# Causal masking of the diagonal blocks in the attention phase: moved from an additive mask matmul before the exponential to a GpSimd select after it

A Trainium2 kernel in raw Bass, reviewed for correctness before it was run.

## The reference

~~~python
import numpy as np
import jax
import jax.numpy as jnp
def _softmax(x, axis=-1):
    return jax.nn.softmax(x, axis=axis)
def _gelu(x):
    return jax.nn.gelu(x, approximate=True)
def _silu(x):
    return jax.nn.silu(x)
def _sigmoid(x):
    return jax.nn.sigmoid(x)
def _layernorm(x, axis=-1, eps=1e-05):
    m = jnp.mean(x, axis=axis, keepdims=True)
    v = jnp.var(x, axis=axis, keepdims=True)
    return (x - m) / jnp.sqrt(v + eps)
def _scatter_add(tgt, idx, src, axis=0):
    return tgt.at[idx].add(src)
def _segment_sum(src, seg, n):
    return jax.ops.segment_sum(src, seg, n)
kernel_name = 'mk_adaln_d1_jaxref_r4_58890e'
def setup_inputs(seed: int=0):
    np.random.seed(seed)
    _w = jnp.asarray
    def _L0_attn_setup():
        import jax, jax.numpy as jnp
        import numpy as np
        B, T, EMB, HEADS = (4, 512, 256, 16)
        CHUNK = EMB // HEADS
        key = jax.random.key(seed)
        kx, kq, kk, kv, ku = jax.random.split(key, 5)
        s = CHUNK ** (-0.5)
        return {'x': jax.random.normal(kx, (B, T, EMB), jnp.float32), 'Wq': jax.random.normal(kq, (CHUNK, CHUNK), jnp.float32) * s, 'Wk': jax.random.normal(kk, (CHUNK, CHUNK), jnp.float32) * s, 'Wv': jax.random.normal(kv, (CHUNK, CHUNK), jnp.float32) * s, 'Wu': jax.random.normal(ku, (EMB, EMB), jnp.float32) * EMB ** (-0.5), 'bu': jnp.zeros((EMB,), jnp.float32)}
    _L0_attn_in = _L0_attn_setup()
    def _L0_ffn_setup():
        import jax, jax.numpy as jnp
        import numpy as np
        E = 16
        K = 4
        NG = 4
        TG = 2
        SCALE = 2.5
        NORM_TOPK = True
        H = 256
        I = 128
        SH_I = I * 2
        B, S = (2, 512)
        key = jax.random.key(seed)
        ks = jax.random.split(key, 9)
        def w(k, shape, fan_in):
            return jax.random.normal(k, shape, jnp.float32) * (1.0 / np.sqrt(fan_in))
        return {'hidden_states': jax.random.normal(ks[0], (B, S, H), jnp.float32), 'gate_w': w(ks[1], (E, H), H), 'gate_bias': jnp.zeros((E,), jnp.float32), 'Wg': w(ks[2], (E, I, H), H), 'Wu': w(ks[3], (E, I, H), H), 'Wd': w(ks[4], (E, H, I), I), 'Ws_g': w(ks[5], (SH_I, H), H), 'Ws_u': w(ks[6], (SH_I, H), H), 'Ws_d': w(ks[7], (H, SH_I), SH_I)}
    _L0_ffn_in = _L0_ffn_setup()
    _L0_c = _w((lambda *s: np.random.randn(*s).astype(np.float32) * 0.05)(1, 256))
    _L0_wmod = _w((lambda *s: np.random.randn(*s).astype(np.float32) * 0.05)(256, 6 * 256) * 256 ** (-0.5))
    _d = {'L0_attn_x': _L0_attn_in['x'], 'L0_attn_Wq': _L0_attn_in['Wq'], 'L0_attn_Wk': _L0_attn_in['Wk'], 'L0_attn_Wv': _L0_attn_in['Wv'], 'L0_attn_Wu': _L0_attn_in['Wu'], 'L0_attn_bu': _L0_attn_in['bu'], 'L0_ffn_gate_w': _L0_ffn_in['gate_w'], 'L0_ffn_gate_bias': _L0_ffn_in['gate_bias'], 'L0_ffn_Wg': _L0_ffn_in['Wg'], 'L0_ffn_Wu': _L0_ffn_in['Wu'], 'L0_ffn_Wd': _L0_ffn_in['Wd'], 'L0_ffn_Ws_g': _L0_ffn_in['Ws_g'], 'L0_ffn_Ws_u': _L0_ffn_in['Ws_u'], 'L0_ffn_Ws_d': _L0_ffn_in['Ws_d'], 'L0_c': _L0_c, 'L0_wmod': _L0_wmod}
    _x0 = _d['L0_attn_x']
    _d['L0_attn_x'] = jax.random.normal(jax.random.fold_in(jax.random.key(seed), 1), (1, 4096, 256), dtype=_x0.dtype)
    del _x0
    return _d
def reference(L0_attn_x, L0_attn_Wq, L0_attn_Wk, L0_attn_Wv, L0_attn_Wu, L0_attn_bu, L0_ffn_gate_w, L0_ffn_gate_bias, L0_ffn_Wg, L0_ffn_Wu, L0_ffn_Wd, L0_ffn_Ws_g, L0_ffn_Ws_u, L0_ffn_Ws_d, L0_c, L0_wmod):
    def _L0_attn_ref(x, Wq, Wk, Wv, Wu, bu):
        import jax, jax.numpy as jnp
        import numpy as np
        B, T, EMB, HEADS = (4, 512, 256, 16)
        CHUNK = EMB // HEADS
        b, t, d = x.shape
        h = HEADS
        c = d // h
        xh = x.reshape(b, t, h, c)
        scale = d ** (-0.25)
        q = jnp.einsum('bthc,oc->btho', xh, Wq) * scale
        k = jnp.einsum('bthc,oc->btho', xh, Wk) * scale
        v = jnp.einsum('bthc,oc->btho', xh, Wv)
        scores = jnp.einsum('bihc,bjhc->bhij', q, k)
        i = jnp.arange(t)[:, None]
        j = jnp.arange(t)[None, :]
        scores = jnp.where(j > i, -jnp.inf, scores)
        attn = jax.nn.softmax(scores, axis=-1)
        y = jnp.einsum('bhij,bjhc->bihc', attn, v).reshape(b, t, d)
        return y @ Wu.T + bu
    def _L0_ffn_ref(hidden_states, gate_w, gate_bias, Wg, Wu, Wd, Ws_g, Ws_u, Ws_d):
        import jax, jax.numpy as jnp
        import numpy as np
        E = 16
        K = 4
        NG = 4
        TG = 2
        SCALE = 2.5
        NORM_TOPK = True
        H = 256
        I = 128
        SH_I = I * 2
        B, S = (2, 512)
        x = hidden_states
        b, s, h = x.shape
        n = b * s
        xf = x.reshape(n, h)
        logits = xf @ gate_w.T
        scores = jax.nn.sigmoid(logits)
        sfc = scores + gate_bias
        epg = E // NG
        grp = sfc.reshape(n, NG, epg)
        g_scores = jax.lax.top_k(grp, 2)[0].sum(-1)
        _, gidx = jax.lax.top_k(g_scores, TG)
        gmask = jax.nn.one_hot(gidx, NG, dtype=sfc.dtype).sum(1)
        emask = jnp.repeat(gmask, epg, axis=1)
        masked = jnp.where(emask > 0, sfc, -jnp.inf)
        _, topk_idx = jax.lax.top_k(masked, K)
        topk_w = jnp.take_along_axis(scores, topk_idx, axis=1)
        if K > 1 and NORM_TOPK:
            topk_w = topk_w / (topk_w.sum(-1, keepdims=True) + 1e-20)
        topk_w = topk_w * SCALE
        cw = (jax.nn.one_hot(topk_idx, E, dtype=topk_w.dtype) * topk_w[..., None]).sum(1)
        hg = jnp.einsum('nh,eih->nei', xf, Wg)
        hu = jnp.einsum('nh,eih->nei', xf, Wu)
        act = jax.nn.silu(hg) * hu
        y = jnp.einsum('nei,ne,ehi->nh', act, cw, Wd)
        shared = jax.nn.silu(xf @ Ws_g.T) * (xf @ Ws_u.T) @ Ws_d.T
        y = y + shared
        return (x + y.reshape(b, s, h)).astype(hidden_states.dtype)
    x = L0_attn_x
    mod = (_silu(L0_c) @ L0_wmod).reshape(L0_c.shape[0], 6, 1, -1)
    sa, ca, ga, sb, cb, gb = (mod[:, 0], mod[:, 1], mod[:, 2], mod[:, 3], mod[:, 4], mod[:, 5])
    ga = (2 * (ga >= 0) - 1) * jnp.maximum(jnp.abs(ga), 0.25)
    gb = (2 * (gb >= 0) - 1) * jnp.maximum(jnp.abs(gb), 0.25)
    h = _layernorm(x, axis=-1) * (1 + ca) + sa
    x = x + ga * _L0_attn_ref(h, L0_attn_Wq, L0_attn_Wk, L0_attn_Wv, L0_attn_Wu, L0_attn_bu)
    h = _layernorm(x, axis=-1) * (1 + cb) + sb
    x = x + gb * _L0_ffn_ref(h, L0_ffn_gate_w, L0_ffn_gate_bias, L0_ffn_Wg, L0_ffn_Wu, L0_ffn_Wd, L0_ffn_Ws_g, L0_ffn_Ws_u, L0_ffn_Ws_d)
    return x
_drawn_inputs = setup_inputs
def setup_inputs(seed=0):
    import zlib
    import numpy as np
    out = dict(_drawn_inputs(seed))
    spreads = {'L0_attn_bu': (0.0, 0.1), 'L0_ffn_gate_bias': (0.0, 0.1)}
    factors = {}
    for name, (base, spread) in spreads.items():
        noise = np.random.default_rng([zlib.crc32(name.encode()), seed]).standard_normal(out[name].shape)
        drawn = base * np.exp(spread * noise) if base else spread * noise
        out[name] = jnp.asarray(drawn.astype(out[name].dtype))
    for name, factor in factors.items():
        out[name] = (out[name] * factor).astype(out[name].dtype)
    return out
~~~

## The kernel before

This version passed the check below.

Parts that the change does not touch are left out, as marked.

~~~python
from contextlib import ExitStack
import concourse.bass as bass
from concourse import mybir
F32 = mybir.dt.float32
F32R = mybir.dt.float32r
BF16 = mybir.dt.bfloat16
ALU = mybir.AluOpType
ACT = mybir.ActivationFunctionType
AX_X = mybir.AxisListType.X
P = 128
T = 4096
D = 256
H = 16
C = D // H
NS = D // P
NT = T // P
BW = 512
NB = T // BW
TPB = BW // P
EPS = 1e-5
MASKED = -1e30
FLOOR = 0.25
HPAD = H + 1
QPARTS = (0, 0, 0, 1, 1, 2)
KPARTS = (0, 1, 2, 0, 1, 0)
ROWS = C * len(QPARTS)
SROWS = ROWS + 2
E = 16
TOPK = 4
NG = 4
TG = 2
RSCALE = 2.5
I = 128
U = E + 2
WU = 2 * NS * I + D
LEAD = 5
SW = 1
S_SLOTS = 3
ST_SLOTS = 3
M_SLOTS = 4
def prepare(nc, t, d):
    with ExitStack() as ctx:
        def sb(name, shape, dt):
            return ctx.enter_context(nc.sbuf_tensor(name, shape, dt))
        def sem(name):
            return ctx.enter_context(nc.semaphore(name))
        QKR = 4
# ... lines 48 to 67 left out
        tp = [ctx.enter_context(nc.psum_tensor(f"tp{i}", [P, BW], F32)) for i in range(2)]
        qk = [ctx.enter_context(nc.psum_tensor(f"qk{i}", [P, BW], F32)) for i in range(QKR)]
        modp = ctx.enter_context(nc.psum_tensor("modp", [P, BW], F32))
# ... lines 71 to 79 left out
        GT = NT // 4
        chunks = [(b, s, w) for b in range(NB) for s in range(NS) for w in range(2)]
        with nc.Block() as block:
            @block.sync
            def _(sp):
                xv = d["x"].rearrange("a (n p) c -> p (a n) c", p=P)
                sp.dma_start(ccol[:, :], d["c"].rearrange("a (s p) -> p (a s)", p=P),
                             allow_slow_non_contiguous=True).then_inc(s_c, 16)
                sp.dma_start(wmod[:, :, :], d["wmod"].rearrange("(s p) n -> p s n", p=P)).then_inc(s_wm, 16)
                for g in range(4):
                    sp.dma_start(t["x"][:, g * GT:(g + 1) * GT, :], xv[:, g * GT:(g + 1) * GT, :]).then_inc(s_x[g], 16)
                sp.wait_ge(s_const, 1)
                for which in ("qs", "ks"):
                    for k in range(3):
                        sp.dma_start(d[which][k, D:HPAD * C, :], t["qst"][0][0:C, :]).then_inc(s_zero, 16)
                for c, (b, s, w) in enumerate(chunks):
                    sp.wait_ge(s_p3, c + 1)
# ... lines 97 to 102 left out
            def _(pool):
                n = [0]
                def link(ins):
                    n[0] += 1
                    ins.then_inc(s_pool, 1)
                    pool.wait_ge(s_pool, n[0])
                link(pool.memset(t["qst"][0][0:C, :], 0.0))
                pool.memset(half[:, :], -0.5).then_inc(s_const, 1)
                link(pool.memset(t["identf"][:, :], 0.0))
                link(pool.affine_select(out=t["identf"][:, :], in_=t["identf"][:, :], compare_op=ALU.not_equal,
                                        fill=1.0, base=0, pattern=[[-1, P]], channel_multiplier=1))
                link(pool.memset(onb[:, :, :], 1.0))
                link(pool.affine_select(out=onb[:, :, :], in_=onb[:, :, :], compare_op=ALU.is_ge, fill=0.0,
                                        base=0, pattern=[[-C, P // C], [0, C]], channel_multiplier=1))
                link(pool.affine_select(out=onb[:, :, :], in_=onb[:, :, :], compare_op=ALU.is_ge, fill=0.0,
                                        base=C - 1, pattern=[[C, P // C], [0, C]], channel_multiplier=-1))
                link(pool.memset(ones1[:, :], 1.0))
                link(pool.memset(t["maskq"][:, :], 0.0))
                link(pool.affine_select(out=t["maskq"][:, :], in_=t["maskq"][:, :], compare_op=ALU.is_ge,
                                        fill=MASKED, base=0, pattern=[[-1, P]], channel_multiplier=1))
                link(pool.memset(t["maskk"][:, :], 0.0))
                link(pool.affine_select(out=t["maskk"][:, :], in_=t["maskk"][:, :], compare_op=ALU.is_ge,
                                        fill=MASKED, base=0, pattern=[[1, P]], channel_multiplier=-1))
                link(pool.memset(t["v"][:, :, D:HPAD * C], 0.0))
                for i in range(2):
                    link(pool.memset(t["vpad"][i][:, :, C:32], 0.0))
                    link(pool.memset(t["vpad"][i][:, :, C:C + 1], 1.0))
                    link(pool.memset(t["kst"][i][ROWS:P, :], 1.0))
                    link(pool.memset(t["qst"][i][ROWS:P, :], 0.0))
                pool.memset(half[:, :], -0.5).then_inc(s_const, 1)
                pool.wait_ge(s_const, 2)
                def power(g):
                    pool.wait_ge(s_ve, g + 1)
                    c0, c1 = g * GT, (g + 1) * GT
                    pool.tensor_tensor(rstd[:, c0:c1], ve[:, c0:c1], half[:, c0:c1], ALU.pow).then_inc(s_rstd, 1)
                power(0)
                power(1)
                for c, (b, s, w) in enumerate(chunks):
                    pool.wait_ge(s_p2, c + 1)
                    i = c % QKR
                    pool.tensor_tensor(parts[:, i, 2, :], rest[:, i, :], parts[:, i, 1, :],
                                       ALU.subtract).then_inc(s_p3, 1)
                    if c % 4 == 3 and b % 2 == 0 and b // 2 + 2 < 4:
                        power(b // 2 + 2)
            @block.vector
            def _(dve):
# ... lines 149 to 153 left out
                dve.wait_ge(s_const, 2)
                link(dve.tensor_copy(t["identb"][:, :], t["identf"][:, :]))
                dve.wait_ge(s_wr, 16 * 3 * P // C)
                scale = float(D) ** -0.25
# ... lines 158 to 163 left out
                def modulation():
                    dve.wait_ge(s_modp, 1)
                    link(dve.tensor_copy(t["mod"][:, :], modp[:, 0:12]))
                    for j in (1, 4):
                        dve.tensor_scalar(t["mod"][:, 2 * j:2 * j + 2], t["mod"][:, 2 * j:2 * j + 2],
                                          1.0, None, ALU.add).then_inc(s_mod, 1)
                def gates():
                    floor_gate(t["mod"][:, 10:12], gbt)
                    link(dve.tensor_copy(t["gb"][:, :], gbt[:, 0, :]))
                    link(dve.tensor_copy(gtmp[:, 0, :], modp[0:1, 16:16 + D]))
# ... lines 174 to 224 left out
            def _(act):
# ... lines 226 to 232 left out
                def modulated(b):
                    for s in range(NS):
                        act.wait_ge(s_tp, NS * b + s + 1)
                        act.activation(hT[:, b, s, :], tp[s][:, :], ACT.Identity,
                                       scale=t["mod"][:, 2 + s:3 + s], bias=t["mod"][:, s:s + 1]).then_inc(s_hT, 1)
                def part2(c):
                    i = c % QKR
                    act.wait_ge(s_r, c + 1)
                    act.activation(parts[:, i, 1, :], rest[:, i, :], ACT.Copy).then_inc(s_p2, 1)
                modulated(0)
                for c, (b, s, w) in enumerate(chunks):
                    i = c % QKR
                    if c % 4 == 0 and b + 1 < NB:
                        modulated(b + 1)
                    act.wait_ge(s_qk, c + 1)
                    if c >= QKR:
                        act.wait_ge(s_store[i], 16 * (c // QKR))
                    act.activation(parts[:, i, 0, :], qk[i][:, :], ACT.Copy).then_inc(s_p1, 1)
                    if c >= 1:
                        part2(c - 1)
                part2(len(chunks) - 1)
            @block.tensor
            def _(pe):
# ... lines 256 to 276 left out
                turn(0)
                for c, (b, s, w) in enumerate(chunks):
                    if c % 4 == 0:
                        if b + 1 < NB:
                            turn(b + 1)
                        pe.wait_ge(s_hT, 2 * b + 2)
                    if c >= QKR:
                        pe.wait_ge(s_r, c - QKR + 1)
                    pe.matmul(qk[c % QKR][:, :], wbd[:, w, :], hT[:, b, s, :],
                              start=True, stop=True).then_inc(s_qk, 1)
                pe.wait_ge(s_mod, 3)
                pe.matmul(modp[:, :], ones1[:, :], grow[:, :], start=True, stop=True).then_inc(s_bc, 1)
PV_LAG, YO_LAG, MT_LAG = 6, 5, 9
UNITS = [(slot, j, k) for slot in (0, 1) for j in range(NB) for k in range(TPB * (j + 1))]
NU = len(UNITS)
WRAP = 12
def tile_jobs(slot, j):
    jobs = []
    for r in range(TPB):
        keys = (TPB * j + r + 1) * P
        for c in range(-(-keys // (SW * BW))):
            jobs.append((slot, j, r, c, c * SW * BW, min(keys, (c + 1) * SW * BW)))
    return [(x, i == len(jobs) - 1) for i, x in enumerate(jobs)]
def schedule():
    ahead = [job for j in range(LEAD) for job in tile_jobs(0, j)]
    pair = [job for slot, j in [(0, j) for j in range(LEAD, NB)] + [(1, j) for j in range(NB)] +
            [(0, j) for j in range(LEAD)] for job in tile_jobs(slot, j)]
    cost = [x[5] - x[4] + 200 for x, _ in pair]
    events, later, sent = [], [], 0
    def maxima(job, at):
        nonlocal later, sent
        x, last = job
        if last:
            due = [e for _, e in later if e[0] == "MT"][:-(M_SLOTS - 2)]
            events.extend(due)
            later = [(w, e) for w, e in later if e not in due]
        events.append(("S", (sent, x, last)))
        sent += 1
        if last:
            later.append((at + MT_LAG, ("MT", (x[0], x[1]))))
    for i, job in enumerate(ahead):
        maxima(job, -MT_LAG)
        if i % 3 == 2 and i // 3 < NT // 2:
            events.append(("VP", i // 3))
    assert len(ahead) // 3 >= NT // 2
    events.append(("V", 0))
    events += [e for _, e in later]
    later = []
    cut, spent, n = 0, 0, 0
    for s in range(NU + WRAP):
        if s == WRAP:
            cut = len(events)
        if s == NU:
            assert n == len(pair)
            spent, n = 0, 0
        events += [e for at, e in later if at == s]
        later = [(at, e) for at, e in later if at != s]
        slot, j, k = UNITS[s % NU]
        early = [e for _, e in later if k == 0 and e == ("MT", (slot, j))]
        events += early
        later = [(at, e) for at, e in later if e not in early]
        events.append(("ST", (s, slot, j, k)))
        if k == TPB * NB - 1:
            later.append((s + 3, ("FREE", slot)))
        if k == 3 and j == 3:
            later.append((s + 1, ("V", 1 - slot)))
        if s >= WRAP and (s - WRAP) % (NU // 4) == 0:
            events.append(("X", (s - WRAP) // (NU // 4)))
        g = s - PV_LAG
        if g >= 0 and g % TPB == 0:
            slot, j, k = UNITS[g % NU]
            events.append(("PV", (g // TPB, slot, j, k // TPB)))
            if k // TPB == j:
                later += [(s + 1, ("OD", (slot, j))), (s + 1 + YO_LAG, ("YO", (slot, j)))]
        while n < len(pair) and spent <= sum(cost) * (s % NU + 1) / NU:
            maxima(pair[n], s)
            spent += cost[n]
            n += 1
    assert not [e for e in events[:cut] if e[0] in ("YO", "FREE")]
    return events[:cut], events[cut:]
class Ledger:
    def __init__(self, eng, sems):
        self.eng, self.sems = eng, sems
        self.n, self.seen, self.base = {}, {}, {}
    def raised(self, name, by=1):
        self.n[name] = self.n.get(name, 0) + by
        return self.n[name]
    def wait(self, name, mark=None):
        mark = self.n.get(name, 0) if mark is None else mark
        if mark > self.seen.get(name, 0):
            self.seen[name] = mark
            self.eng.wait_ge(self.sems[name], mark - self.base.get(name, 0))
    def settle(self):
        self.eng.drain()
        for name in sorted(self.seen):
            by = self.seen[name] - self.base.get(name, 0)
            if by:
                self.eng.nop().then_inc(self.sems[name], -by)
            self.base[name] = self.seen[name]
    def ahead(self):
        return {name: n - self.base.get(name, 0) for name, n in self.n.items()}
def attend(nc, t, d):
    with ExitStack() as ctx:
        def sb(name, shape, dt):
            return ctx.enter_context(nc.sbuf_tensor(name, shape, dt))
        NP = 8
        prob = sb("prob", [P, NP, BW], F32)
        mx = sb("mx", [P, M_SLOTS, TPB, NB // SW], F32)
        mq = sb("mq", [P, M_SLOTS, TPB], F32)
        nm = sb("nm", [P, M_SLOTS, TPB], F32)
        mt = sb("mt", [P, M_SLOTS, TPB, 2], BF16)
        od = sb("od", [P, 2, BW], F32)
        ys = sb("ys", [P, 2, TPB, C + 1], F32)
        rl = sb("rl", [P, 2, TPB], F32)
        tok = sb("tok", [1, 2], F32)
        S = [ctx.enter_context(nc.psum_tensor(f"S{i}", [P, SW * BW], F32)) for i in range(S_SLOTS)]
        ST = [ctx.enter_context(nc.psum_tensor(f"ST{i}", [P, BW], F32)) for i in range(ST_SLOTS)]
        O = ctx.enter_context(nc.psum_tensor("O", [P, BW], F32))
        M = ctx.enter_context(nc.psum_tensor("M", [P, BW], F32))
        names = ("s_full", "s_read", "s_last_read", "st_full", "exp_done", "pv_done", "od_done", "m_full",
                 "m_split", "mt_full", "m_copied", "y_full", "y_done", "v_full", "dve_chain", "pool_chain",
                 "heads_free", "stack0", "stack1", "y_chain")
        q = {n: ctx.enter_context(nc.semaphore("at_" + n)) for n in names}
        s_vp, s_vc = ctx.enter_context(nc.semaphore("vp_full")), ctx.enter_context(nc.semaphore("v_copied"))
        qst, kst, vpad = t["qst"], t["kst"], t["vpad"]
        prologue, turn = schedule()
        def run(eng, section, over=()):
            def part(events, h):
                section(events, led, h)
                for name in over:
                    led.wait(name)
                led.settle()
            led = Ledger(eng, q)
# ... lines 410 to 415 left out
        LOADED = 16 * (len(QPARTS) + len(KPARTS))
        def load(sp, slot, head):
            row = head * C
            for name, st, parts in (("qs", qst[slot], QPARTS), ("ks", kst[slot], KPARTS)):
                for i, k in enumerate(parts):
                    sp.dma_start(st[i * C:(i + 1) * C, :], d[name][k, bass.ds(row, C), :]
                                 ).then_inc(q[f"stack{slot}"], 16)
        with nc.Block() as block:
# ... lines 424 to 435 left out
            def _(pe):
                read = []
                mrow = {}
                def section(events, led, _):
                    if not read:
                        led.raised("stack0", LOADED)
                        led.wait("stack0")
                    for kind, e in events:
                        if kind == "S":
                            n, (slot, j, r, c, k0, k1), last = e
                            if read and j == 0 and r == 0:
                                led.raised(f"stack{slot}", LOADED)
                                led.wait(f"stack{slot}")
                            if n >= S_SLOTS:
                                led.wait(*read[n - S_SLOTS])
                            src = "s_last_read" if last else "s_read"
                            read.append((src, led.raised(src)))
                            qc = (TPB * j + r) * P
                            for a in range(k0, k1, BW):
                                b = min(a + BW, k1)
                                diag = b == qc + P
                                ins = pe.matmul(S[n % S_SLOTS][:, a - k0:b - k0], qst[slot][0:ROWS, qc:qc + P],
                                                kst[slot][0:ROWS, a:b], start=True, stop=not diag)
                                if diag:
                                    ins = pe.matmul(S[n % S_SLOTS][:, b - P - k0:b - k0], t["identb"][:, :],
                                                    t["maskq"][:, :], start=False, stop=True)
                            ins.then_inc(q["s_full"], 1)
                        elif kind == "VP":
                            if e >= ST_SLOTS:
                                pe.wait_ge(s_vc, e - ST_SLOTS + 1)
                            for i in range(2):
                                n = 2 * e + i
                                for s in range(NS):
                                    ins = pe.matmul(ST[e % ST_SLOTS][:, i * D + s * P:i * D + (s + 1) * P],
                                                    t["h2"][:, n // TPB, s, n % TPB * P:(n % TPB + 1) * P],
                                                    t["wbd"][:, 2, :], start=True, stop=True)
                            ins.then_inc(s_vp, 1)
                        elif kind == "MT":
                            slot, j = e
                            led.raised("mt_full")
                            led.wait("mt_full")
                            led.wait("m_copied")
                            led.wait("y_done")
                            for i in range(TPB):
                                ins = pe.matmul(M[ROWS:SROWS, i * P:(i + 1) * P], mt[:, j % M_SLOTS, i, :],
                                                t["identb"][:, :], start=True, stop=True)
                            ins.then_inc(q["m_split"], 1)
                            mrow[e] = led.raised("m_copied")
                        elif kind == "ST":
                            s, slot, j, k = e
                            if k == 0:
                                led.wait("m_copied", mrow[(slot, j)])
                            if s == 0:
                                pe.wait_ge(s_vc, NT // 2)
                            led.wait("exp_done", s - ST_SLOTS + 1)
                            c0 = max(0, k - TPB * j) * P
                            diag = k >= TPB * j
                            q0 = j * BW
                            ins = pe.matmul(ST[s % ST_SLOTS][:, c0:BW], kst[slot][0:SROWS, k * P:(k + 1) * P],
                                            qst[slot][0:SROWS, q0 + c0:q0 + BW], start=True, stop=not diag)
                            if diag:
                                ins = pe.matmul(ST[s % ST_SLOTS][:, c0:c0 + P], t["identb"][:, :],
                                                t["maskk"][:, :], start=False, stop=True)
                            ins.then_inc(q["st_full"], 1)
                            led.raised("exp_done")
                        elif kind == "PV":
                            g, slot, j, G = e
                            if G == 0:
                                led.wait("od_done")
                                if j == 0:
                                    led.raised("v_full")
                                    led.wait("v_full")
                            led.wait("exp_done", TPB * (g + 1))
                            for r in range(TPB):
                                k = TPB * G + r
                                c0 = r * P if G == j else 0
                                row = 32 * r if j else 0
                                ins = pe.matmul(O[row:row + 32, c0:BW], vpad[slot][:, k, :],
                                                prob[:, (TPB * g + r) % NP, c0:BW],
                                                start=(G == 0 if j else r == 0),
                                                stop=(G == j if j else r == 3), tile_position=(0, row),
                                                skip_group_check=True)
                            ins.then_inc(q["pv_done"], 1)
                            if G == j:
                                led.raised("od_done")
                        elif kind == "YO":
                            slot, j = e
                            led.wait("od_done")
                            led.wait("m_copied")
                            led.wait("y_done")
                            rows = P if j else 32
                            for i in range(TPB):
                                ins = pe.transpose(M[:, i * P:i * P + rows], od[0:rows, j % 2, i * P:(i + 1) * P],
                                                   t["identf"][0:rows, 0:rows])
                            ins.then_inc(q["y_full"], 1)
                            led.raised("y_done")
                run(pe, section, over=("m_copied", "y_done"))
            @block.scalar
            def _(act):
                def vcopy(slot, head):
                    act.activation(vpad[slot][:, :, 0:C], t["v"][:, :, bass.ds(head * C, C)],
                                   ACT.Copy).then_inc(q["v_full"], 1)
                def section(events, led, h):
                    for kind, e in events:
                        if kind == "VP":
                            act.wait_ge(s_vp, e + 1)
                            act.activation(t["v"][:, 2 * e:2 * e + 2, 0:D],
                                           ST[e % ST_SLOTS][:, :].rearrange("p (a n) -> p a n", a=2),
                                           ACT.Copy).then_inc(s_vc, 1)
                        elif kind == "MT":
                            slot, j = e
                            led.raised("m_split")
                            led.wait("m_split")
                            act.activation(qst[slot][ROWS:SROWS, j * BW:(j + 1) * BW], M[ROWS:SROWS, :],
                                           ACT.Copy).then_inc(q["m_copied"], 1)
                        elif kind == "ST":
                            s, slot, j, k = e
                            led.raised("st_full")
                            led.wait("st_full")
                            if s % TPB == 0:
                                led.wait("pv_done", (s - NP) // TPB + 1)
                            c0 = max(0, k - TPB * j) * P
                            act.activation(prob[:, s % NP, c0:BW], ST[s % ST_SLOTS][:, c0:BW],
                                           ACT.Exp).then_inc(q["exp_done"], 1)
                        elif kind == "PV":
                            led.raised("pv_done")
                        elif kind == "OD":
                            slot, j = e
                            led.wait("pv_done")
                            rows = P if j else 32
                            act.activation(od[0:rows, j % 2, :], O[0:rows, :], ACT.Copy).then_inc(q["od_done"], 1)
                        elif kind == "V":
                            if events is prologue:
                                act.wait_ge(s_vc, NT // 2)
                                vcopy(0, 0)
                            else:
                                vcopy(e, h + (1 if e else 2))
                        elif kind == "FREE":
                            act.activation(tok[:, 0:1], t["mod"][0:1, 0:1], ACT.Copy).then_inc(q["heads_free"], 1)
                run(act, section)
            @block.vector
            def _(dve):
                def section(events, led, h):
                    for kind, e in events:
                        if kind == "S":
                            n, (slot, j, r, c, k0, k1), last = e
                            led.raised("s_full")
                            led.wait("s_full")
                            ins = dve.tensor_reduce(mx[:, j % M_SLOTS, r, c:c + 1], S[n % S_SLOTS][:, 0:k1 - k0],
                                                    AX_X, ALU.max)
                            if not last:
                                ins.then_inc(q["s_read"], 1)
                                continue
                            ins.then_inc(q["dve_chain"], 1)
                            led.raised("dve_chain")
                            led.wait("dve_chain")
                            dve.tensor_reduce(mq[:, j % M_SLOTS, :], mx[:, j % M_SLOTS, :, 0:c + 1], AX_X,
                                              ALU.max).then_inc(q["m_full"], 1)
                        elif kind == "YO":
                            slot, j = e
                            led.raised("y_full")
                            led.wait("y_full")
                            y = ys[:, j % 2, :, :]
                            if j:
                                part = M[:, :].rearrange("p (a r c) -> p a c r", a=TPB, r=4)[:, :, 0:C + 1, :]
                                dve.tensor_reduce(y, part, AX_X, ALU.add).then_inc(q["y_chain"], 1)
                            else:
                                part = M[:, :].rearrange("p (a c) -> p a c", a=TPB)[:, :, 0:C + 1]
                                dve.tensor_copy(y, part).then_inc(q["y_chain"], 1)
                            led.raised("y_chain")
                            led.wait("y_chain")
                            dve.reciprocal(rl[:, j % 2, :], y[:, :, C]).then_inc(q["y_chain"], 1)
                            led.raised("y_chain")
                            led.wait("y_chain")
                            dve.tensor_tensor(
                                t["y"][:, TPB * j:TPB * j + TPB, bass.ds((h + slot) * C, C)], y[:, :, 0:C],
                                rl[:, j % 2, :].unsqueeze(2).broadcast_to([P, TPB, C]),
                                ALU.mult).then_inc(q["y_done"], 1)
                run(dve, section)
            @block.gpsimd
            def _(pool):
                def section(events, led, h):
                    for kind, e in events:
                        if kind == "X":
                            x = t["x"][:, bass.ds(h * 2 + e, 1), :].rearrange("p a n -> p (a n)")
                            pool.tensor_tensor(x, x, t["gab"][:, D:2 * D], ALU.add)
                        elif kind == "S" and e[2]:
                            j = e[1][1] % M_SLOTS
                            led.raised("m_full")
                            led.wait("m_full")
                            pool.tensor_scalar(nm[:, j, :], mq[:, j, :], -1.0, None,
                                               ALU.mult).then_inc(q["s_last_read"], 1)
                            pool.tensor_scalar(mt[:, j, :, 0], mq[:, j, :], -1.0, None,
                                               ALU.mult).then_inc(q["pool_chain"], 1)
                            led.raised("pool_chain")
                            led.wait("pool_chain")
                            pool.tensor_tensor(mt[:, j, :, 1], nm[:, j, :], mt[:, j, :, 0],
                                               ALU.subtract).then_inc(q["mt_full"], 1)
                run(pool, section)
def project(nc, t, d):
    with ExitStack() as ctx:
        def sb(name, shape, dt):
            return ctx.enter_context(nc.sbuf_tensor(name, shape, dt))
        def sem(name):
            return ctx.enter_context(nc.semaphore(name))
        WR = 3
        QT = 2 * TPB
# ... lines 643 to 664 left out
        tpy = [ctx.enter_context(nc.psum_tensor(f"tpy{i}", [P, BW], F32)) for i in range(2)]
        pj = [ctx.enter_context(nc.psum_tensor(f"pj{i}", [P, BW], F32)) for i in range(2)]
        tpx = [ctx.enter_context(nc.psum_tensor(f"tpx{i}", [P, BW], F32)) for i in range(2)]
        gl = [ctx.enter_context(nc.psum_tensor(f"gl{i}", [P, 2, P], F32)) for i in range(2)]
# ... lines 669 to 675 left out
        STEPS = NB + 5
        with nc.Block() as block:
# ... lines 678 to 684 left out
            def _(act):
# ... lines 686 to 688 left out
                def turned(b):
                    if b >= 1:
                        act.wait_ge(s_pj, 2 * b)
                    for s in range(NS):
                        act.wait_ge(s_tpy, NS * b + s + 1)
                        act.activation(yT[:, s, :], tpy[s][:, :], ACT.Copy).then_inc(s_yT, 1)
                def sigmoid(g):
                    act.wait_ge(s_gl, g + 1)
# ... lines 697 to 699 left out
                def weights(g):
                    act.wait_ge(s_tpc, g + 1)
                    act.activation(cwT[:, g, :], gl[g % 2][:, 1, :], ACT.Copy).then_inc(s_cwT, 1)
                    act.wait_ge(s_cwT, g + 1)
                    dst = d["cw"][g].rearrange("e (a k) -> (e a) k", k=P)
                    act.dma_start(dst, cwT[:, g, :]).then_inc(s_cwo, 16)
                def high(u):
                    act.wait_ge(s_w[u % WR], 16 * (u // WR + 1))
                    act.activation(whi[:, u, :], wraw[:, u % WR, :], ACT.Copy).then_inc(s_hi, 1)
                def modulated(b):
                    for s in range(NS):
                        act.wait_ge(s_tpx, NS * b + s + 1)
                        act.activation(t["h2"][:, b, s, :], tpx[s][:, :], ACT.Identity,
                                       scale=t["mod"][:, 8 + s:9 + s],
                                       bias=t["mod"][:, 6 + s:7 + s]).then_inc(s_h2, 1)
                    act.wait_ge(s_x1r, 2 * (b + 1))
                    act.dma_start(d["x1"][b], t["x"][:, TPB * b:TPB * b + TPB, :].rearrange(
# ... lines 717 to 880 left out
def experts(nc, t, d):
    with ExitStack() as ctx:
        def sb(name, shape, dt):
            return ctx.enter_context(nc.sbuf_tensor(name, shape, dt))
        whi, wlo, h2 = t["whi"], t["wlo"], t["h2"]
        HC = E // 4
# ... lines 887 to 895 left out
        hg = [ctx.enter_context(nc.psum_tensor(f"hg{i}", [P, BW], F32)) for i in range(2)]
        hu = [ctx.enter_context(nc.psum_tensor(f"hu{i}", [P, BW], F32)) for i in range(2)]
        ya = [ctx.enter_context(nc.psum_tensor(f"ya{i}", [P, NS, BW], F32)) for i in range(2)]
# ... lines 899 to 901 left out
        q = {n: ctx.enter_context(nc.semaphore("ex_" + n)) for n in names}
# ... lines 903 to 910 left out
        NQ = len(seq)
        with nc.Block() as block:
# ... lines 913 to 992 left out
            def _(act):
# ... lines 994 to 998 left out
                def token(name):
                    act.activation(tok[:, 0:1], t["mod"][0:1, 0:1], ACT.Copy).then_inc(q[name], 1)
                def high(n):
                    act.wait_ge(q["pr_full"], n + 1)
                    act.activation(ahi[:, n % 2, :], pr[:, n % 2, :], ACT.Copy).then_inc(q["ahi_done"], 1)
                    if seq[n][1] < E and seq[n][1] % HC == HC - 1:
                        token("cw_free")
# ... lines 1006 to 1057 left out
def build(nc, d):
    with ExitStack() as ctx:
        def sb(c, name, shape, dt):
            return c.enter_context(nc.sbuf_tensor(name, shape, dt))
        t = {}
        t["identf"] = sb(ctx, "identf", [P, P], F32)
        t["mod"] = sb(ctx, "mod", [P, 12], F32)
        t["gb"] = sb(ctx, "gb", [P, NS], F32)
        t["h2"] = sb(ctx, "h2", [P, NB, NS, BW], F32)
        t["y"] = t["h2"][:, :, :, :].rearrange("p b s n -> p (b s n)").rearrange("p (i n) -> p i n", n=D)
        with ExitStack() as mid:
            t["gab"] = sb(mid, "gab", [P, 2 * D], F32)
            t["x"] = sb(mid, "xres", [P, NT, D], F32)
            with ExitStack() as early:
                t["identb"] = sb(early, "identb", [P, P], BF16)
                t["maskq"] = sb(early, "maskq", [P, P], BF16)
                t["maskk"] = sb(early, "maskk", [P, P], BF16)
                t["wbd"] = sb(early, "wbd", [P, 3, P], F32)
                t["v"] = sb(early, "v", [P, NT, HPAD * C], F32)
                t["vpad"] = [sb(early, f"vpad{i}", [P, NT, 32], F32) for i in range(2)]
                t["qst"] = [sb(early, f"qst{i}", [P, T], BF16) for i in range(2)]
                t["kst"] = [sb(early, f"kst{i}", [P, T], BF16) for i in range(2)]
                prepare(nc, t, d)
                attend(nc, t, d)
            for name in ("whi", "wlo"):
                t[name] = ctx.enter_context(nc.sbuf_tensor(name, [P, U, WU], F32R, side="right"))
            project(nc, t, d)
        experts(nc, t, d)
_OUT = ((1, T, D), "float32")
def kernel(**inputs):
# ... lines 1088 to 1102 left out
    arrays = {f"in_{k}": _np.ascontiguousarray(v) for k, v in arrays.items()}
    nc = _bacc.Bacc("TRN2", target_bir_lowering=False, num_devices=1)
    d = {k[3:]: nc.dram_tensor(k, v.shape, mybir.dt.from_np(v.dtype), kind="ExternalInput").ap()
         for k, v in arrays.items()}
    for name in ("qs", "ks"):
        d[name] = nc.dram_tensor(name, [3, HPAD * C, T], BF16).ap()
    d["x1"] = nc.dram_tensor("x1", [NB, P, TPB * D], F32).ap()
    d["cw"] = nc.dram_tensor("cw", [NB // 2, E, 2 * BW], F32).ap()
    out = nc.dram_tensor("out_0", _OUT[0], mybir.dt.from_np(_np.dtype(_OUT[1])), kind="ExternalOutput").ap()
# ... lines 1112 to 1116 left out
~~~

## The change

The change takes the second matmul, which added `maskk` into the transposed scores of each diagonal block, off TensorE. ScalarE now exponentiates the diagonal 128×128 square unmasked and raises `diag_exp`. GpSimd then zeroes the entries with key above query in `prob` using `affine_select` and raises `masked`. The PV matmuls of a diagonal group wait for `masked`, and a new `DIAG` event two units after each diagonal `ST` places this work in the static schedule.

~~~diff
--- before.py
+++ after.py
@@ -119,11 +119,8 @@
                 link(pool.memset(ones1[:, :], 1.0))
                 link(pool.memset(t["maskq"][:, :], 0.0))
                 link(pool.affine_select(out=t["maskq"][:, :], in_=t["maskq"][:, :], compare_op=ALU.is_ge,
                                         fill=MASKED, base=0, pattern=[[-1, P]], channel_multiplier=1))
-                link(pool.memset(t["maskk"][:, :], 0.0))
-                link(pool.affine_select(out=t["maskk"][:, :], in_=t["maskk"][:, :], compare_op=ALU.is_ge,
-                                        fill=MASKED, base=0, pattern=[[1, P]], channel_multiplier=-1))
                 link(pool.memset(t["v"][:, :, D:HPAD * C], 0.0))
                 for i in range(2):
                     link(pool.memset(t["vpad"][i][:, :, C:32], 0.0))
                     link(pool.memset(t["vpad"][i][:, :, C:C + 1], 1.0))
@@ -285,9 +282,9 @@
                     pe.matmul(qk[c % QKR][:, :], wbd[:, w, :], hT[:, b, s, :],
                               start=True, stop=True).then_inc(s_qk, 1)
                 pe.wait_ge(s_mod, 3)
                 pe.matmul(modp[:, :], ones1[:, :], grow[:, :], start=True, stop=True).then_inc(s_bc, 1)
-PV_LAG, YO_LAG, MT_LAG = 6, 5, 9
+PV_LAG, YO_LAG, MT_LAG, DIAG_LAG = 6, 5, 9, 2
 UNITS = [(slot, j, k) for slot in (0, 1) for j in range(NB) for k in range(TPB * (j + 1))]
 NU = len(UNITS)
 WRAP = 12
 def tile_jobs(slot, j):
@@ -335,8 +332,10 @@
         early = [e for _, e in later if k == 0 and e == ("MT", (slot, j))]
         events += early
         later = [(at, e) for at, e in later if e not in early]
         events.append(("ST", (s, slot, j, k)))
+        if k >= TPB * j:
+            later.append((s + DIAG_LAG, ("DIAG", (s, j, k))))
         if k == TPB * NB - 1:
             later.append((s + 3, ("FREE", slot)))
         if k == 3 and j == 3:
             later.append((s + 1, ("V", 1 - slot)))
@@ -392,9 +391,9 @@
         S = [ctx.enter_context(nc.psum_tensor(f"S{i}", [P, SW * BW], F32)) for i in range(S_SLOTS)]
         ST = [ctx.enter_context(nc.psum_tensor(f"ST{i}", [P, BW], F32)) for i in range(ST_SLOTS)]
         O = ctx.enter_context(nc.psum_tensor("O", [P, BW], F32))
         M = ctx.enter_context(nc.psum_tensor("M", [P, BW], F32))
-        names = ("s_full", "s_read", "s_last_read", "st_full", "exp_done", "pv_done", "od_done", "m_full",
+        names = ("s_full", "s_read", "s_last_read", "st_full", "exp_done", "pv_done", "od_done", "diag_exp", "masked", "m_full",
                  "m_split", "mt_full", "m_copied", "y_full", "y_done", "v_full", "dve_chain", "pool_chain",
                  "heads_free", "stack0", "stack1", "y_chain")
         q = {n: ctx.enter_context(nc.semaphore("at_" + n)) for n in names}
         s_vp, s_vc = ctx.enter_context(nc.semaphore("vp_full")), ctx.enter_context(nc.semaphore("v_copied"))
@@ -488,25 +487,25 @@
                             if s == 0:
                                 pe.wait_ge(s_vc, NT // 2)
                             led.wait("exp_done", s - ST_SLOTS + 1)
                             c0 = max(0, k - TPB * j) * P
-                            diag = k >= TPB * j
                             q0 = j * BW
-                            ins = pe.matmul(ST[s % ST_SLOTS][:, c0:BW], kst[slot][0:SROWS, k * P:(k + 1) * P],
-                                            qst[slot][0:SROWS, q0 + c0:q0 + BW], start=True, stop=not diag)
-                            if diag:
-                                ins = pe.matmul(ST[s % ST_SLOTS][:, c0:c0 + P], t["identb"][:, :],
-                                                t["maskk"][:, :], start=False, stop=True)
-                            ins.then_inc(q["st_full"], 1)
+                            pe.matmul(ST[s % ST_SLOTS][:, c0:BW], kst[slot][0:SROWS, k * P:(k + 1) * P],
+                                      qst[slot][0:SROWS, q0 + c0:q0 + BW], start=True, stop=True
+                                      ).then_inc(q["st_full"], 1)
                             led.raised("exp_done")
+                        elif kind == "DIAG":
+                            led.raised("masked")
                         elif kind == "PV":
                             g, slot, j, G = e
                             if G == 0:
                                 led.wait("od_done")
                                 if j == 0:
                                     led.raised("v_full")
                                     led.wait("v_full")
                             led.wait("exp_done", TPB * (g + 1))
+                            if G == j:
+                                led.wait("masked")
                             for r in range(TPB):
                                 k = TPB * G + r
                                 c0 = r * P if G == j else 0
                                 row = 32 * r if j else 0
@@ -554,10 +553,16 @@
                             led.wait("st_full")
                             if s % TPB == 0:
                                 led.wait("pv_done", (s - NP) // TPB + 1)
                             c0 = max(0, k - TPB * j) * P
+                            if k >= TPB * j and c0 + P < BW:
+                                act.activation(prob[:, s % NP, c0:c0 + P], ST[s % ST_SLOTS][:, c0:c0 + P],
+                                               ACT.Exp).then_inc(q["diag_exp"], 1)
+                                c0 += P
                             act.activation(prob[:, s % NP, c0:BW], ST[s % ST_SLOTS][:, c0:BW],
                                            ACT.Exp).then_inc(q["exp_done"], 1)
+                            if k == TPB * j + TPB - 1:
+                                act.activation(tok[:, 0:1], t["mod"][0:1, 0:1], ACT.Copy).then_inc(q["diag_exp"], 1)
                         elif kind == "PV":
                             led.raised("pv_done")
                         elif kind == "OD":
                             slot, j = e
@@ -618,8 +623,16 @@
                     for kind, e in events:
                         if kind == "X":
                             x = t["x"][:, bass.ds(h * 2 + e, 1), :].rearrange("p a n -> p (a n)")
                             pool.tensor_tensor(x, x, t["gab"][:, D:2 * D], ALU.add)
+                        elif kind == "DIAG":
+                            s, j, k = e
+                            c0 = (k - TPB * j) * P
+                            led.raised("diag_exp")
+                            led.wait("diag_exp")
+                            square = prob[:, s % NP, c0:c0 + P]
+                            pool.affine_select(out=square, in_=square, compare_op=ALU.is_ge, fill=0.0, base=0,
+                                               pattern=[[1, P]], channel_multiplier=-1).then_inc(q["masked"], 1)
                         elif kind == "S" and e[2]:
                             j = e[1][1] % M_SLOTS
                             led.raised("m_full")
                             led.wait("m_full")
@@ -1070,9 +1083,8 @@
             t["x"] = sb(mid, "xres", [P, NT, D], F32)
             with ExitStack() as early:
                 t["identb"] = sb(early, "identb", [P, P], BF16)
                 t["maskq"] = sb(early, "maskq", [P, P], BF16)
-                t["maskk"] = sb(early, "maskk", [P, P], BF16)
                 t["wbd"] = sb(early, "wbd", [P, 3, P], F32)
                 t["v"] = sb(early, "v", [P, NT, HPAD * C], F32)
                 t["vpad"] = [sb(early, f"vpad{i}", [P, NT, 32], F32) for i in range(2)]
                 t["qst"] = [sb(early, f"qst{i}", [P, T], BF16) for i in range(2)]
~~~

## The check

The check is the build for the chip, then a run in the instruction-level simulator with its race detector on. The run must end, and the outputs must be finite and agree with the reference within bounds. The ways it can end:

A. it passes
B. a data race: two accesses to the same memory (SBUF, PSUM or DRAM) that nothing orders, a PSUM bank conflict among them
C. a semaphore race: a wait that different increments can meet, or an increment or clear that is not ordered with a wait and can change what the wait sees
D. deadlock or hang: instructions wait on each other for ever, whether the build finds the cycle, the simulator stops, or the run times out
E. NaN or inf turns up in an output or on the way
F. wrong values: finite, but they differ from the reference by more than the check allows
G. a read of memory that was never written or still holds another tile's data, or an access out of bounds
H. the build refuses the kernel: no space, an operand or instruction that the hardware rules do not allow, or a check of the builder such as low-precision accumulation
I. the chip stops the program with an error

## The review, before the run

**`prob`, the buffer with a new writer.** ScalarE writes the square. GpSimd rewrites it after `led.wait("diag_exp")`. TensorE reads it after `led.wait("masked")`.
- `DIAG` for unit s is emitted at s+2, so group g's four fall at 4g+2 to 4g+5. Its PV comes at 4g+6, so all four are counted before the wait.
- Diagonal groups are exactly those with `G == j`.
- The slot is reused at s+8 behind `led.wait("pv_done", (s - NP) // TPB + 1)`. That PV already waited for `masked`, so GpSimd has finished.
- The second exponential, on `c0+P:BW`, may overlap GpSimd's work but touches disjoint columns.

**`diag_exp` counts.** Rows 0 to 2 of a diagonal group raise it from the square's exponential. Row 3 has c0=384, so `c0 + P < BW` is false, and the one-element token raises it instead. That gives one increment per diagonal unit in unit order, matching one GpSimd wait per `DIAG`.

**Loop balance.**
- The prologue runs units 0..11, of which 0..3 and 8..11 are diagonal. ScalarE raises 8, and GpSimd consumes 6 (units 0..3, 8 and 9).
- The turn starts with `DIAG` for units 10 and 11, then handles 56 for units 12..287 and 6 for units 288..297. That is 64, equal to ScalarE's 56+8.
- On TensorE, `masked` ends the prologue with n=6 and seen=4, from the PV at s=6. It ends the turn with n=70 and seen=68, so two are ahead both times.
- Each new semaphore has one waiting engine, so `settle` subtracts it once. NU=288 is a multiple of NP=8, so `s % NP` survives the wrap.

**Deadlock.** Every new wait points backwards in the shared event list. The tightest case is the slot boundary. The PV of units 140..143 also counts `DIAG(144)`, which needs exp(144). That exponential waits only for PV groups 0..34, which were issued earlier.

**ST banks.** `exp_done` is raised by the second exponential, so it also covers the square's read if completions on ScalarE are in order. The passing version already relies on in-order completion. `mx` columns signalled only by `s_read` are read after a later `dve_chain` wait, and `nm` is read after a later `pool_chain` wait. The row-3 token rests on the same rule.

**Mask sense.** Partition is key and free index is query. `pattern=[[1, P]]` with `channel_multiplier=-1` and `is_ge` keeps query ≥ key, the same predicate as the removed `maskk`. The slice starts at c0, so `base=0` is right.

**Numerics.** Future keys are now exponentiated against a causal maximum. Scores carry a total scale of 1/16 over 16 channels of layer-normed data. Their spread is a fraction of one, and a generous bound on the difference is about 25. Fp32 overflow needs about 88. The select overwrites these values with 0 before the row sum in the ones column is formed. The padded head gives zeros and exp(0)=1.

**Build.** The visible uses of `maskk` are all removed. `link` counts dynamically, so dropping two links is harmless. GpSimd touches only SBUF. The same in-place fp32 `affine_select` already builds in `prepare`. Two more semaphores are a small addition.

**Least trusted place: `tok[:, 0:1]`.** The token after unit 143 and the `FREE` token in iteration 146 write the same word from ScalarE.
- Between them, ST(145) proves only exps through 142, and ST(146) comes after `FREE`. No semaphore proves that the first token completed.
- The token at unit 147 follows `FREE` just as closely.
- The two writes come from one strict-FIFO engine with other activations between them, and nothing reads the value. Program order should settle it, unless the detector demands a semaphore for same-engine write-after-write.

Chances: A 76%, B 12%, C 3%, D 3%, E 1%, F 2%, G 1%, H 2%, I 0%.

Forecast: A

## The result

The version failed with a data race.

~~~text
RaceCondition: Single-core race (core 0)
WRITE(tok) without proper synchronization with prior op WRITE(tok) which is Activation instruction #319, but this WRITE is only synchronized with Activation instructions through #317.
Prior Instruction I-3517 : ACT Activation out=[dt.float32@tok_set:[[2, 1], [1, 1]]] in=[dt.float32@mod_set:[[12, 1], [1, 1]], 0, 1, 0] func=ActivationFunctionType.Copy  update:S[at_diag_exp]++1
Current Instruction I-3525 : ACT Activation out=[dt.float32@tok_set:[[2, 1], [1, 1]]] in=[dt.float32@mod_set:[[12, 1], [1, 1]], 0, 1, 0] func=ActivationFunctionType.Copy  update:S[at_heads_free]++1
~~~

## The repair

A later version passed the same check. Against the failing version:

~~~diff
--- before.py
+++ after.py
@@ -381,19 +381,19 @@
         NP = 8
         prob = sb("prob", [P, NP, BW], F32)
         mx = sb("mx", [P, M_SLOTS, TPB, NB // SW], F32)
         mq = sb("mq", [P, M_SLOTS, TPB], F32)
         nm = sb("nm", [P, M_SLOTS, TPB], F32)
         mt = sb("mt", [P, M_SLOTS, TPB, 2], BF16)
         od = sb("od", [P, 2, BW], F32)
         ys = sb("ys", [P, 2, TPB, C + 1], F32)
         rl = sb("rl", [P, 2, TPB], F32)
-        tok = sb("tok", [1, 2], F32)
+        tok = sb("tok", [1, 2 * NB + 2], F32)
         S = [ctx.enter_context(nc.psum_tensor(f"S{i}", [P, SW * BW], F32)) for i in range(S_SLOTS)]
         ST = [ctx.enter_context(nc.psum_tensor(f"ST{i}", [P, BW], F32)) for i in range(ST_SLOTS)]
         O = ctx.enter_context(nc.psum_tensor("O", [P, BW], F32))
         M = ctx.enter_context(nc.psum_tensor("M", [P, BW], F32))
         names = ("s_full", "s_read", "s_last_read", "st_full", "exp_done", "pv_done", "od_done", "diag_exp", "masked", "m_full",
                  "m_split", "mt_full", "m_copied", "y_full", "y_done", "v_full", "dve_chain", "pool_chain",
                  "heads_free", "stack0", "stack1", "y_chain")
         q = {n: ctx.enter_context(nc.semaphore("at_" + n)) for n in names}
         s_vp, s_vc = ctx.enter_context(nc.semaphore("vp_full")), ctx.enter_context(nc.semaphore("v_copied"))
@@ -555,34 +555,38 @@
                                 led.wait("pv_done", (s - NP) // TPB + 1)
                             c0 = max(0, k - TPB * j) * P
                             if k >= TPB * j and c0 + P < BW:
                                 act.activation(prob[:, s % NP, c0:c0 + P], ST[s % ST_SLOTS][:, c0:c0 + P],
                                                ACT.Exp).then_inc(q["diag_exp"], 1)
                                 c0 += P
                             act.activation(prob[:, s % NP, c0:BW], ST[s % ST_SLOTS][:, c0:BW],
                                            ACT.Exp).then_inc(q["exp_done"], 1)
                             if k == TPB * j + TPB - 1:
-                                act.activation(tok[:, 0:1], t["mod"][0:1, 0:1], ACT.Copy).then_inc(q["diag_exp"], 1)
+                                i = slot * NB + j
+                                act.activation(tok[:, i:i + 1], t["mod"][0:1, 0:1],
+                                               ACT.Copy).then_inc(q["diag_exp"], 1)
                         elif kind == "PV":
                             led.raised("pv_done")
                         elif kind == "OD":
                             slot, j = e
                             led.wait("pv_done")
                             rows = P if j else 32
                             act.activation(od[0:rows, j % 2, :], O[0:rows, :], ACT.Copy).then_inc(q["od_done"], 1)
                         elif kind == "V":
                             if events is prologue:
                                 act.wait_ge(s_vc, NT // 2)
                                 vcopy(0, 0)
                             else:
                                 vcopy(e, h + (1 if e else 2))
                         elif kind == "FREE":
-                            act.activation(tok[:, 0:1], t["mod"][0:1, 0:1], ACT.Copy).then_inc(q["heads_free"], 1)
+                            i = 2 * NB + e
+                            act.activation(tok[:, i:i + 1], t["mod"][0:1, 0:1],
+                                           ACT.Copy).then_inc(q["heads_free"], 1)
                 run(act, section)
             @block.vector
             def _(dve):
                 def section(events, led, h):
                     for kind, e in events:
                         if kind == "S":
                             n, (slot, j, r, c, k0, k1), last = e
                             led.raised("s_full")
                             led.wait("s_full")
~~~

## Which parts matter

Each of these was run through the same check:

- only the part of the repair at lines 390 to 390 (from `tok = sb("tok", [1, 2], F32)`) of the failing version: failed with a data race, as before
- only the part of the repair at lines 564 to 564 (from `act.activation(tok[:, 0:1], t["mod"][0:1, 0:1], ACT.Copy).then_inc(q["`) of the failing version: was refused by the build ("IndexError: slice (Some(2), Some(3), None) for dimension 1 is out of range [0, 2] for [1, 2] /   line 582, in _: run(act, section) /   line 412, in run: part(turn, pair * 2)")
- only the part of the repair at lines 579 to 579 (from `act.activation(tok[:, 0:1], t["mod"][0:1, 0:1], ACT.Copy).then_inc(q["`) of the failing version: was refused by the build ("IndexError: slice (Some(16), Some(17), None) for dimension 1 is out of range [0, 2] for [1, 2] /   line 582, in _: run(act, section) /   line 412, in run: part(turn, pair * 2)")
- the repair without its part at lines 390 to 390 (from `tok = sb("tok", [1, 2], F32)`) of the failing version: was refused by the build ("IndexError: slice (Some(2), Some(3), None) for dimension 1 is out of range [0, 2] for [1, 2] /   line 584, in _: run(act, section) /   line 412, in run: part(turn, pair * 2)")
- the repair without its part at lines 564 to 564 (from `act.activation(tok[:, 0:1], t["mod"][0:1, 0:1], ACT.Copy).then_inc(q["`) of the failing version: passed the check
- the repair without its part at lines 579 to 579 (from `act.activation(tok[:, 0:1], t["mod"][0:1, 0:1], ACT.Copy).then_inc(q["`) of the failing version: failed with a data race, as before

## Why

**The fault.** Two ScalarE activations write the same word with no wait ordering them. The change added one at the last row of each diagonal group: `act.activation(tok[:, 0:1], t["mod"][0:1, 0:1], ACT.Copy).then_inc(q["diag_exp"], 1)`. The other was already there under `FREE`, writing `tok[:, 0:1]` and raising `heads_free`. The message names this pair: prior `update:S[at_diag_exp]++1`, current `update:S[at_heads_free]++1`.

**Order of events.** `FREE` is queued by `later.append((s + 3, ("FREE", slot)))` when `k == TPB * NB - 1`. That holds at units 143 and 287, which also end a diagonal group and so emit a token. For unit 143, ScalarE runs exp(143), the token, both exponentials of 144, both of 145, then `FREE` ahead of `ST(146)`.

The newest thing ScalarE has waited for by then is `st_full` of unit 145. TensorE issued that matmul after `led.wait("exp_done", s - ST_SLOTS + 1)`, which is 143 increments, so exps 0 to 142. The wait on `pv_done` at unit 144 reaches no further.

If #317 is the second exp(142), exp(143) is #318 and the token is #319, as the message reads. The instruction numbers agree:
- after the token come two waits and two exponentials for unit 144;
- then one wait and two exponentials for unit 145;
- so `FREE` is the eighth instruction after it, and I-3525 is eight after I-3517.

This assumes no `MT` event falls in between. Unit 287 has the same pattern. However, 288 exponentials plus 64 extra activations already make 352 by its token, so a running count of 319 points to unit 143. Left-out lines prevent an exact total.

**The reverse pair.** `FREE` also precedes a token closely: after `FREE` at 290, `ST(291)` proves only exps through 288. The run without the part at line 579 supports this. There `FREE` still writes word 0, the token of unit 143 moves to word 7, and the token of unit 291 (slot 0, j = 0) writes word 0. That run still raced. Its message is not printed, so the pair is inferred.

**The repair.** What cures it is moving `FREE` to its own words, `i = 2 * NB + e`, together with widening `tok` so that those words exist.
- The repair without the part at line 564 passed, so separate words per diagonal token are not needed. Those tokens are at least four units apart, and the `st_full` wait for unit 147 already proves exp(144), which follows the token of 143.
- The widening alone still raced.
- Either index change alone was refused with the `IndexError`.

The repair adds no ordering. It removes the shared address, which is a true cure here because the word is only a place to write and no printed line uses its value.

A smaller repair is to let `FREE` write `tok[:, 1:2]`, which already exists and which no printed line of `attend` writes. The two `FREE` writes are 144 units apart. Not run.

The masking itself (`DIAG`, `affine_select`, the `masked` wait, removing `maskk`) is not part of the racing pair. The same logic passes in the repaired version.

## On a chip

No harm to the output is to be expected: both writes copy the same `t["mod"][0:1, 0:1]`, and no printed line reads `tok`, so either order leaves the same result and both increments still happen. This rests on the code; the Trainium skill's page "PSUM — Partial Sum Buffer" also calls the ScalarE queue strict FIFO. Nothing was run on a chip.

## The review in hindsight

The review found the exact pair, named it the least trusted place and did the right arithmetic: "ST(145) proves only exps through 142." It also saw the reverse pair at unit 147. Then it chose A because "Program order should settle it, unless the detector demands a semaphore for same-engine write-after-write." That proviso was the question, and the code points to the answer.

In `prepare`, `link` waits on GpSimd's own semaphore between two overlapping memsets of `t["vpad"][i]`, a plain same-engine write-after-write, though `link` waits after every instruction it wraps. `dve_chain`, `y_chain` and `pool_chain` do the same for same-engine reads.

The precedent it gave for the `ST` banks and the row-3 token, "The passing version already relies on in-order completion", was right there but covers a different case. There a wait on a later instruction's semaphore vouches for earlier ones on that engine. For `tok`, no wait that ScalarE passed before `FREE` reached the token or anything after it. Its own sentence "No semaphore proves that the first token completed" should have decided for B.

## What to carry to other kernels

When a change adds a dummy instruction just to raise a semaphore, give its output its own word where possible, and check the waits between each write of that word and the next one, its own repeats included. Here the check reported two ScalarE writes to one word as a race because no wait covered the first, although no printed line reads the value. The accumulating matmuls into `S`, which also follow each other without a wait, were not reported in the passing versions. The message counts a wait on a later ScalarE instruction as covering the earlier ones ("through #317"), so find the newest instruction proven complete and compare it with the earlier writer. Do not carry that counting over to DMAs, which do not complete in issue order, or to an increment on a `nop` with no wait or drain before it, which is no completion signal for the engine's earlier work.
